# A change to a kernel

A Trainium2 kernel in Tile for eight cores. Each change is traced through the code before it is run; then its result is given, and at the end why.

## The inputs

From the reference program:

~~~python
kernel_name = 'mk_adj_preln_d2_adj_r2_fa68f9'
~~~

The reference program's inputs, by name, type and shape, before any split over the cores:

~~~text
x: bfloat16 [16, 512, 256]
adj: bfloat16 [512, 512]
L0_gnn_w_qkv: bfloat16 [256, 768]
L0_gnn_w_proj: bfloat16 [256, 256]
L0_gnn_b_proj: bfloat16 [256]
L0_gnn_ln_gamma: bfloat16 [256]
L0_gnn_ln_beta: bfloat16 [256]
L1_gnn_Wq: bfloat16 [256, 256]
L1_gnn_bq: bfloat16 [256]
L1_gnn_Wk: bfloat16 [256, 256]
L1_gnn_bk: bfloat16 [256]
L1_gnn_Wv: bfloat16 [256, 256]
L1_gnn_bv: bfloat16 [256]
L1_gnn_Wo: bfloat16 [256, 256]
L1_gnn_bo: bfloat16 [256]
~~~

## The kernel

This version passes the check below.

~~~python
import concourse.bass as bass
import concourse.tile as tile
from concourse import mybir
F32 = mybir.dt.float32
I16 = mybir.dt.int16
BF16 = mybir.dt.bfloat16
NEG = -1.0e9
ALU = mybir.AluOpType
AF = mybir.ActivationFunctionType
SCALE = 32.0 ** -0.5
EPS = 1e-5
LAG = 4
def input_shard_spec():
    return {"x": (("core_a", "core_b", "hbm"), None, None)}
def unit_list():
    us = []
    for l in range(2):
        for b in range(2):
            for hf in range(2):
                if hf == 0:
                    us += [(l, b, hf, g, kp, hp) for kp in range(2) for g in range(2) for hp in range(2)]
                else:
                    us += [(l, b, hf, g, kp, hp) for g in range(2) for kp in range(2) for hp in range(2)]
    return us
def mask_engine(l, b, hf, i):
    if (l, b, hf) == (1, 1, 1):
        return "VGVGVVVV"[i]
    return "GVGVGVGV"[i]
def kernel(tc, ins, outs):
    nc = tc.nc
    out = outs[0]
    with (
        tc.sbuf_pool(name="const", bufs=1) as cp,
        tc.sbuf_pool(name="work", bufs=2) as wp,
        tc.psum_pool(name="ps_s", bufs=2) as ps_s,
        tc.psum_pool(name="ps_o", bufs=2) as ps_o,
        tc.psum_pool(name="ps_m", bufs=2) as ps_m,
        tc.manual_schedule(engines={mybir.EngineType.PE, mybir.EngineType.Activation, mybir.EngineType.DVE, mybir.EngineType.Pool}),
    ):
        nc.scalar.preload_act_table_set("natural_log_exp_and_others")
        xs = [cp.tile([128, 4, 256], BF16, name=f"x{b}") for b in range(2)]
        xv = [ins["x"][b].rearrange("(p t) d -> p t d", t=4) for b in range(2)]
        wqkv = cp.tile([128, 2, 768], BF16, name="wqkv")
        adj = cp.tile([128, 4, 512], BF16, name="adj")
        nc.sync.dma_start(out=xs[0][:, 0:2, :], in_=xv[0][:, 0:2, :])
        nc.scalar.dma_start(out=xs[0][:, 2:4, :], in_=xv[0][:, 2:4, :])
        nc.sync.dma_start(out=wqkv[:], in_=ins["L0_gnn_w_qkv"][:].rearrange("(c p) n -> p c n", p=128))
        nc.scalar.dma_start(out=xs[1][:], in_=xv[1])
        nc.sync.dma_start(out=adj[:], in_=ins["adj"][:].rearrange("(p t) d -> p t d", t=4))
        W = {}
        for n in ("L0_gnn_w_proj", "L1_gnn_Wq", "L1_gnn_Wk", "L1_gnn_Wv", "L1_gnn_Wo"):
            W[n] = cp.tile([128, 2, 256], BF16, name="w" + n)
        bc = {}
        for n in ("L0_gnn_b_proj", "L0_gnn_ln_gamma", "L0_gnn_ln_beta", "L1_gnn_bo"):
            bc[n] = cp.tile([128, 256], BF16, name="b" + n)
        bcol, braw = {}, {}
        for n in ("L1_gnn_bq", "L1_gnn_bk", "L1_gnn_bv"):
            braw[n] = cp.tile([128, 2], BF16, name="r" + n)
            bcol[n] = cp.tile([128, 2], F32, name="c" + n)
        def ldw(n):
            nc.sync.dma_start(out=W[n][:], in_=ins[n][:].rearrange("(c p) n -> p c n", p=128))
        def ldb(n):
            nc.sync.dma_start(out=bc[n][:], in_=ins[n][:].unsqueeze(0).broadcast_to([128, 256]))
        ldb("L0_gnn_ln_beta")
        ldw("L0_gnn_w_proj")
        ldb("L0_gnn_b_proj")
        ldb("L0_gnn_ln_gamma")
        for n in ("L1_gnn_Wv", "L1_gnn_Wk", "L1_gnn_Wq"):
            ldw(n)
        for n in ("L1_gnn_bq", "L1_gnn_bk", "L1_gnn_bv"):
            nc.sync.dma_start(out=braw[n][:], in_=ins[n][:].rearrange("(c p) -> p c", p=128))
        ldw("L1_gnn_Wo")
        ldb("L1_gnn_bo")
        warmw = cp.tile([128, 512], BF16, name="warmw")
        nc.vector.memset(warmw[:], 0.0)
        ident = cp.tile([128, 128], BF16, name="ident")
        nc.gpsimd.memset(ident[:], 0.0)
        nc.gpsimd.affine_select(out=ident[:], in_=ident[:], compare_op=ALU.not_equal, fill=1.0,
                                base=0, pattern=[[-1, 128]], channel_multiplier=1)
        epsc = cp.tile([128, 1], F32, name="epsc")
        nc.gpsimd.memset(epsc[:], EPS)
        inv = cp.tile([128, 128], BF16, name="inv")
        nc.gpsimd.memset(inv[:], 1.0 / 128.0)
        vaug = {}
        for l in range(2):
            for b in range(2):
                vaug[l, b] = cp.tile([128, 4, 8, 33], BF16, name=f"vaug{l}{b}")
                nc.gpsimd.memset(vaug[l, b][:, :, :, 32:33], 1.0)
        maskU = cp.tile([128, 4, 512], I16, name="maskU")
        maskB = cp.tile([128, 4, 512], BF16, name="maskB")
        m_live = [0]
        def m_tile(shape, dt, name):
            m_live[0] += 1
            return ps_m.tile(shape, dt, name=name, tag="m")
        def m_free():
            m_live[0] -= 1
        def masks(hf):
            for kp in range(2):
                mp = m_tile([128, 2, 2, 128], BF16, "mp")
                for k2 in range(2):
                    for j in range(2):
                        nc.tensor.transpose(mp[:, k2, j, :], adj[:, 2 * hf + j, :].rearrange("p (a k) -> p a k", k=4)[:, :, 2 * kp + k2], ident[:])
                sl = (slice(None), slice(2 * kp, 2 * kp + 2), slice(hf * 256, hf * 256 + 256))
                nc.vector.tensor_scalar(maskU[sl], mp[:].rearrange("p k t a -> p k (t a)"), 0.0, -1.0, ALU.not_equal, ALU.mult)
                m_free()
                nc.vector.tensor_scalar(maskB[sl], maskU[sl], 1.0, NEG, ALU.add, ALU.mult)
                yield 0, 512
        qz = [cp.tile([128, 2, 4, 512], BF16, name=f"qz{b}") for b in range(2)]
        for b in range(2):
            nc.gpsimd.memset(qz[b][:].bitcast(F32), 0.0)
        def pad_q(l, b, hf):
            pr = pros[l, b]
            for j in range(4):
                nc.sync.dma_start(out=qz[b][32 * j:32 * j + 32, :, j, hf * 256:(hf + 1) * 256],
                                  in_=pr.qk[32 * j:32 * j + 32, 0, :, hf * 256:(hf + 1) * 256])
            pr.done.add(("qz", hf))
        def bn_steps(src, tag):
            mv = wp.tile([128, 2, 2], F32, name="mv" + tag, tag="mv", bufs=6)
            st = wp.tile([128, 2, 6], F32, name="st", tag="st", bufs=4)
            for t in range(2):
                nc.vector.bn_stats(st[:, t, :], src[:, t, :])
                yield None
            for t in range(2):
                nc.vector.bn_aggr(mv[:, t, :], st[:, t, :])
            yield mv
        def bn(src, tag):
            return list(bn_steps(src, tag))[-1]
        def rstd_of(mv, tag):
            rstd = wp.tile([128, 2], F32, name="rstd" + tag, tag="rstd", bufs=6)
            nc.scalar.activation(rstd[:], mv[:, :, 1], AF.Ln, bias=epsc[:])
            nc.scalar.activation(rstd[:], rstd[:], AF.Exp, scale=-0.5)
            return rstd
        def nmr_of(mv, rstd):
            nmr = wp.tile([128, 2], F32, name="nmr", tag="nmr", bufs=4)
            nc.vector.scalar_tensor_tensor(nmr[:], mv[:, :, 0], -1.0, rstd[:], ALU.mult, ALU.mult)
            return nmr
        class Pro:
            pass
        pros = {(l, b): Pro() for l in range(2) for b in range(2)}
        for l in range(2):
            for b in range(2):
                pr = pros[l, b]
                pr.done = set()
                pr.hT = cp.tile([128, 2, 512], BF16, name=f"hT{l}{b}")
                pr.qk = cp.tile([128, 2, 2, 512], BF16, name=f"qk{l}{b}")
        def norm_pool(X, nmr, rstd, tag):
            h = wp.tile([128, 2, 256], BF16, name="h" + tag, tag="h", bufs=4)
            for t in range(2):
                nc.gpsimd.tensor_scalar(h[:, t, :], X[:, t, :], rstd[:, t:t + 1], nmr[:, t:t + 1], ALU.mult, ALU.add)
            return h
        def norm(X, mv, rstd, tag):
            h = wp.tile([128, 2, 256], BF16, name="h" + tag, tag="h", bufs=4)
            for t in range(2):
                nc.vector.tensor_scalar(h[:, t, :], X[:, t, :], mv[:, t, 0:1], rstd[:, t:t + 1], ALU.subtract, ALU.mult)
            return h
        def hT_of(pr, h, hf, on_act=False):
            hp = m_tile([128, 2, 256], BF16, "hp")
            for t in range(2):
                for c in range(2):
                    nc.tensor.transpose(hp[:, c, t * 128:(t + 1) * 128], h[:, t, c * 128:(c + 1) * 128], ident[:])
            if on_act:
                nc.scalar.activation(pr.hT[:, :, hf * 256:(hf + 1) * 256], hp[:], AF.Relu)
            else:
                nc.vector.tensor_scalar(pr.hT[:, :, hf * 256:(hf + 1) * 256], hp[:], 0.0, None, ALU.max)
            m_free()
        def qk_of(l, b, hf, g, split=False):
            pr = pros[l, b]
            pp = m_tile([128, 2, 256], F32, "pp")
            for i, nm in enumerate("qk"):
                for c in range(2):
                    if l == 0:
                        w = wqkv[:, c, i * 256 + g * 128: i * 256 + (g + 1) * 128]
                    else:
                        w = W["L1_gnn_W" + nm][:, c, g * 128:(g + 1) * 128]
                    nc.tensor.matmul(pp[:, i, :], w, pr.hT[:, c, hf * 256:(hf + 1) * 256], start=(c == 0), stop=(c == 1))
            if not split:
                yield 1, -1
            dst = pr.qk[:, :, g, hf * 256:(hf + 1) * 256]
            if split:
                nc.scalar.copy(dst[:, 0], pp[:, 0, :])
                nc.vector.tensor_copy(dst[:, 1], pp[:, 1, :])
            elif l == 0:
                nc.vector.tensor_copy(dst, pp[:])
            else:
                for i, nm in enumerate("qk"):
                    nc.vector.tensor_scalar(dst[:, i], pp[:, i, :], bcol["L1_gnn_b" + nm][:, g:g + 1], None, ALU.add)
            m_free()
            pr.done.add(("qk", hf, g))
            if g == 1 and (l, b, hf) != (0, 0, 0):
                pad_q(l, b, hf)
        def v_of(l, b, hf):
            pr = pros[l, b]
            vp = m_tile([128, 2, 256], F32, "vp")
            for j in range(2):
                t = hf * 2 + j
                for c in range(2):
                    w = wqkv[:, c, 512:768] if l == 0 else W["L1_gnn_Wv"][:, c, :]
                    nc.tensor.matmul(vp[:, j, :], pr.hT[:, c, t * 128:(t + 1) * 128], w, start=(c == 0), stop=(c == 1))
            yield 1, -1
            dst = vaug[l, b][:, 2 * hf:2 * hf + 2, :, 0:32]
            src = vp[:].rearrange("p t (h d) -> p t h d", d=32)
            if l == 0:
                nc.vector.tensor_copy(dst, src)
            else:
                nc.scalar.copy(dst, src)
            m_free()
            pr.done.add(("v", hf))
        def pro_gen(l, b, hf, h):
            hT_of(pros[l, b], h, hf)
            yield 1, 1024
            yield from qk_of(l, b, hf, 0)
            yield 0, 1024
            yield from qk_of(l, b, hf, 1)
            yield 0, 1024
            yield from v_of(l, b, hf)
        def b2(t):
            return t[:].unsqueeze(1).broadcast_to([128, 2, 256])
        xb, x1 = {}, {}
        crow = cp.tile([128, 256], BF16, name="crow")
        bvb = cp.tile([128, 2, 128], BF16, name="bvb")
        def make_crow():
            for n in ("L1_gnn_bq", "L1_gnn_bk", "L1_gnn_bv"):
                nc.gpsimd.tensor_copy(bcol[n][:], braw[n][:])
            for c in range(2):
                nc.gpsimd.tensor_scalar(bvb[:, c, :], inv[:], 128.0, bcol["L1_gnn_bv"][:, c:c + 1], ALU.mult, ALU.mult)
            yield 2, 512
            pc = m_tile([128, 256], F32, "pc")
            for c in range(2):
                nc.tensor.matmul(pc[:], bvb[:, c, :], W["L1_gnn_Wo"][:, c, :], start=(c == 0), stop=(c == 1))
            yield 1, -1
            nc.vector.tensor_tensor(crow[:], pc[:], bc["L1_gnn_bo"][:], ALU.add)
            m_free()
        def make_xb(b):
            xb[b] = cp.tile([128, 4, 256], F32, name=f"xb{b}")
            for hf in range(2):
                nc.gpsimd.tensor_tensor(xb[b][:, 2 * hf:2 * hf + 2, :], xs[b][:, 2 * hf:2 * hf + 2, :], b2(bc["L0_gnn_ln_beta"]), ALU.add)
                yield 4, 0
        every = {(b, hf): cp.tile([128, 8, 512], BF16, name=f"every{b}{hf}") for b in range(2) for hf in range(2)}
        outv = out[:].rearrange("(r b) (p t) d -> b p r (t d)", b=2, t=4)
        def row_tiled(u):
            return u[0:3] == (0, 0, 0)
        def emit_scores(u, e):
            l, b, hf, g, kp, hp = u
            qk = pros[l, b].qk
            q0 = hf * 256
            S = ps_s.tile([128, 2, 2, 256], F32, name="S", tag="S")
            if row_tiled(u):
                for k2 in range(2):
                    kt = kp * 2 + k2
                    for j in range(2):
                        h = hp * 2 + j
                        nc.tensor.matmul(S[:, j, k2, :], qk[32 * h:32 * h + 32, 1, g, kt * 128:(kt + 1) * 128],
                                         qk[32 * h:32 * h + 32, 0, g, q0:q0 + 256],
                                         start=(k2 == 0), stop=True, skip_group_check=True)
            else:
                for k2 in range(2):
                    kt = kp * 2 + k2
                    if e == "E":
                        for j in range(2):
                            nc.tensor.matmul(S[:, k2, j, :], ident[:], maskB[:, kt, q0:q0 + 256], start=(j == 0), stop=False, skip_group_check=True)
                    nc.tensor.matmul(S[:, k2, :, :], qk[:, 1, g, kt * 128:(kt + 1) * 128],
                                     qz[b][:, g, 2 * hp:2 * hp + 2, q0:q0 + 256], start=(e != "E"), stop=True, skip_group_check=True)
            P = wp.tile([128, 2, 2, 256], BF16, name="P", tag="P", bufs=8)
            nc.scalar.activation(P[:], S[:], AF.Exp, scale=SCALE)
            return P
        def emit_mask(u, P, e):
            l, b, hf, g, kp, hp = u
            mk = maskU[:, 2 * kp:2 * kp + 2, hf * 256:(hf + 1) * 256]
            Pi = P[:].bitcast(I16)
            eng = nc.vector if e in "Vv" else nc.gpsimd
            ax = 1 if row_tiled(u) else 2
            eng.tensor_tensor(Pi, Pi, mk.unsqueeze(ax).broadcast_to([128, 2, 2, 256]), ALU.bitwise_and)
        Ot, left, oTs = {}, {}, {}
        def emit_pv(u, P):
            l, b, hf, g, kp, hp = u
            key = (l, b, hf, g)
            first = key not in Ot
            if first:
                Ot[key] = ps_o.tile([128, 2, 256], F32, name="O", tag="O")
                left[key] = 4
            O = Ot[key]
            left[key] -= 1
            for k2 in range(2):
                kt = kp * 2 + k2
                for jh in range(2):
                    h = hp * 2 + jh
                    for j in range(2):
                        nc.tensor.matmul(O[:, j, h * 33:(h + 1) * 33], (P[:, jh, k2, j * 128:(j + 1) * 128] if row_tiled(u) else P[:, k2, jh, j * 128:(j + 1) * 128]),
                                         vaug[l, b][:, kt, 4 * g + h, :],
                                         start=(first and k2 == 0 and jh == 0 and j == 0),
                                         stop=(left[key] == 0 and k2 == 1), skip_group_check=True)
            return finish_g(key, O) if left[key] == 0 else None
        def finish_g(key, O):
            l, b, hf, g = key
            rz = wp.tile([128, 2, 4], F32, name="rz", tag="rz")
            Ov = O[:, :, 0:132].rearrange("p q (h d) -> p q h d", d=33)
            nc.vector.reciprocal(rz[:], Ov[:, :, :, 32])
            osb = wp.tile([128, 2, 128], BF16, name="osb", tag="osb", bufs=3)
            nc.vector.tensor_tensor(osb[:].rearrange("p q (h d) -> p q h d", d=32), Ov[:, :, :, 0:32],
                                    rz[:].unsqueeze(3).broadcast_to([128, 2, 4, 32]), ALU.mult)
            yield 1, 256
            op = m_tile([128, 256], BF16, "op")
            for j in range(2):
                nc.tensor.transpose(op[:, j * 128:(j + 1) * 128], osb[:, j, :], ident[:])
            if (l, b, hf) not in oTs:
                oTs[l, b, hf] = wp.tile([128, 2, 256], BF16, name=f"oT{l}{b}{hf}", tag="oT")
                fin = False
            else:
                fin = True
            oT = oTs[l, b, hf]
            nc.vector.tensor_copy(oT[:, g, :], op[:])
            m_free()
            if not fin:
                return
            yield 1, 1536 if l == 0 else 1024
            w = W["L0_gnn_w_proj"] if l == 0 else W["L1_gnn_Wo"]
            pr = m_tile([128, 2, 256], F32, "pr")
            for j in range(2):
                if l == 0:
                    nc.tensor.matmul(pr[:, j, :], inv[:], bc["L0_gnn_b_proj"][:], start=True, stop=False)
                for c in range(2):
                    nc.tensor.matmul(pr[:, j, :], oT[:, c, j * 128:(j + 1) * 128], w[:, c, :], start=(l == 1 and c == 0), stop=(c == 1))
            if l == 0:
                yield from epi0(b, hf, pr)
            else:
                yield from epi1(b, hf, pr)
        def epi0(b, hf, pr):
            t0 = 2 * hf
            tag = f"e{b}{hf}"
            yield 1, 0
            mv = bn(pr, tag)
            yield 1, 0
            rstd = rstd_of(mv, tag)
            xo = wp.tile([128, 2, 256], F32, name="xo" + tag, tag="xo")
            nc.vector.tensor_tensor(xo[:], pr[:], xb[b][:, t0:t0 + 2, :], ALU.add)
            yield 1, 0
            nmr = nmr_of(mv, rstd)
            z = wp.tile([128, 2, 256], BF16, name="z" + tag, tag="z")
            for t in range(2):
                nc.scalar.activation(z[:, t, :], pr[:, t, :], AF.Identity, bias=nmr[:, t:t + 1], scale=rstd[:, t:t + 1])
            m_free()
            yield 2, 0
            nc.vector.tensor_tensor(z[:], z[:], b2(bc["L0_gnn_ln_gamma"]), ALU.mult)
            X1 = cp.tile([128, 2, 256], F32, name=f"x1_{b}{hf}")
            nc.gpsimd.tensor_tensor(X1[:], z[:], xo[:], ALU.add)
            x1[b, hf] = X1
            yield 2, 0
            mv = bn(X1, tag)
            yield 1, 0
            rstd = rstd_of(mv, tag)
            yield 1, 0
            h = norm_pool(X1, nmr_of(mv, rstd), rstd, tag)
            add(pro_gen(1, b, hf, h), now[0] + 2, 32 + 16 * b, 512)
            yield 6, 0
            nc.gpsimd.tensor_tensor(X1[:], X1[:], b2(crow), ALU.add)
        def epi1(b, hf, pr):
            yield 1, -1
            fin = wp.tile([128, 2, 256], BF16, name=f"fin{b}{hf}", tag="fin")
            nc.vector.tensor_tensor(fin[:], pr[:], x1[b, hf][:], ALU.add)
            m_free()
            ev = every[b, hf]
            with tc.collective(replica_groups=[list(range(8))], shared_outs=[ev[:]], sems=1) as cc:
                (recv,) = cc.sems
                inc = cc.remote_dma_broadcast_einops(ev[:], fin[:].rearrange("p t d -> p (t d)"), remote_sem=recv, repeat="R p f -> S p R f")
                cc.wait_inc(recv, inc, acquire=[ev[:]])
            nc.sync.dma_start(out=outv[b][:, :, hf * 512:(hf + 1) * 512], in_=ev[:])
        active = []
        now = [0]
        def add(gen, at, deadline, m=0):
            active.append([at, gen, deadline, m])
        def advance(e, slot):
            try:
                d, e[3] = next(e[1])
                e[0] = slot + d
            except StopIteration:
                active.remove(e)
        def run_fillers(slot, pe):
            while True:
                ready = [e for e in active if e[0] <= slot and (e[3] <= 0 or (pe > 0 and m_live[0] < 2))]
                if not ready:
                    return
                e = min(ready, key=lambda e: (max(e[3], 1) if e[3] <= 0 else 2, e[3] if e[3] <= 0 else 0, e[2]))
                pe -= e[3] > 0
                advance(e, slot)
        def next_chunk(slot):
            ready = [e for e in active if e[0] <= slot and e[3] > 0]
            if m_live[0] >= 2 or not ready:
                return 0
            return min(ready, key=lambda e: e[2])[3]
        def force(done, what, slot):
            while what not in done:
                ready = [e for e in active if e[3] <= 0 or m_live[0] < 2]
                e = min(ready, key=lambda e: e[2])
                print("forced", what, "at", slot)
                advance(e, slot)
        def seq(*gens):
            first = True
            for g in gens:
                if not first:
                    yield 0, 1024
                first = False
                yield from g
        def warm(n):
            wt = m_tile([128, 512], F32, "warm")
            m_free()
            for i in range(n):
                nc.tensor.matmul(wt[:], warmw[:, 0:128], warmw[:], start=True, stop=True)
        P0 = pros[0, 0]
        warm(8)
        X = [[xs[b][:, 2 * hf:2 * hf + 2, :] for hf in range(2)] for b in range(2)]
        mv0 = bn(X[0][0], "00")
        r0 = rstd_of(mv0, "00")
        mv1 = bn(X[0][1], "01")
        h0 = norm(X[0][0], mv0, r0, "00")
        r1 = rstd_of(mv1, "01")
        hT_of(P0, h0, 0)
        h1 = norm(X[0][1], mv1, r1, "01")
        b10 = bn_steps(X[1][0], "10")
        next(b10)
        for _ in qk_of(0, 0, 0, 0, True):
            pass
        next(b10)
        for _ in qk_of(0, 0, 0, 1, True):
            pass
        hT_of(P0, h1, 1, True)
        mv10 = next(b10)
        def pro0b1():
            r10 = rstd_of(mv10, "10")
            b11 = bn_steps(X[1][1], "11")
            next(b11)
            yield 1, 0
            h = norm_pool(X[1][0], nmr_of(mv10, r10), r10, "10")
            next(b11)
            mv11 = next(b11)
            yield 1, 0
            r11 = rstd_of(mv11, "11")
            yield 1, 0
            h2 = norm_pool(X[1][1], nmr_of(mv11, r11), r11, "11")
            yield 1, 512
            yield from pro_gen(0, 1, 0, h)
            yield 0, 512
            yield from pro_gen(0, 1, 1, h2)
        add(make_xb(0), 4, 12)
        add(make_xb(1), 20, 26)
        add(seq(masks(0), v_of(0, 0, 0), qk_of(0, 0, 1, 0), qk_of(0, 0, 1, 1), v_of(0, 0, 1), masks(1)), 0, 0, 512)
        add(pro0b1(), 1, 14)
        add(make_crow(), 12, 40)
        units = unit_list()
        Ps = {}
        E = [mask_engine(u[0], u[1], u[2], i % 8) for i, u in enumerate(units)]
        for s in range(len(units) + LAG):
            now[0] = s
            if s < len(units):
                u = units[s]
                for hf in {u[2], u[4]}:
                    force(pros[u[0], u[1]].done, ("qk", hf, u[3]), s)
                if not row_tiled(u):
                    force(pros[u[0], u[1]].done, ("qz", u[2]), s)
                Ps[s] = emit_scores(u, E[s])
            run_fillers(s, 0)
            if 0 < s <= len(units) and E[s - 1] != "E":
                emit_mask(units[s - 1], Ps[s - 1], E[s - 1])
            if s >= LAG:
                u = units[s - LAG]
                force(pros[u[0], u[1]].done, ("v", u[4]), s)
                gen = emit_pv(u, Ps.pop(s - LAG))
                if gen is not None:
                    add(gen, s, -1)
            run_fillers(s, 1 if s >= 4 else 2)
        s = len(units) + LAG
        while active:
            s += 1
            run_fillers(s, 8)
~~~

## The check

Each version is built for the chip and then run in the instruction-level simulator with its race detector on. The run must end, and the outputs must be finite and agree with the reference within bounds. A version can fail by a data race, a semaphore race, a deadlock, NaN or inf, wrong values, a read of memory that it has not written, or a refusal by the build. The simulator fills memory that was never written with NaN and refuses most reads of bytes that still belong to an earlier tile. Tile gives a tile its slot at its first write; tiles of one tag take their slots in the order in which the code first writes them, while other ready work may be reordered; a deadlock over slots is found when the kernel is built. The race detector takes semaphore waits and drains, with what follows from them, as order. Queue order serves between TensorE's matmuls and transposes, except in the row-tile case below; on another engine it does not order a compute instruction's write after an earlier compute instruction's read, whatever the distance. It also counts as data races, when nothing orders them, two engines on one PSUM bank and 32-partition quadrant, reads included; two matmuls from different row tiles of one tiling mode into one bank and quadrant; and two Pool instructions in which different Q7 cores both read or both write the same 16 partitions, the cores being counted from each operand's start partition. A wait on an engine's compute instruction covers its earlier compute instructions. Most reads of SBUF or PSUM bytes last written under another tensor's name are refused, padding included.

## Change 1, to the kernel above

~~~diff
--- before.py
+++ after.py
@@ -207,12 +207,12 @@
             pr.done.add(("v", hf))
         def pro_gen(l, b, hf, h):
             hT_of(pros[l, b], h, hf)
-            yield 1, 1024
+            yield (1 if (l, b, hf) == (1, 0, 1) else 2), 1024
             yield from qk_of(l, b, hf, 0)
             yield 0, 1024
+            yield from v_of(l, b, hf)
+            yield 0, 1024
             yield from qk_of(l, b, hf, 1)
-            yield 0, 1024
-            yield from v_of(l, b, hf)
         def b2(t):
             return t[:].unsqueeze(1).broadcast_to([128, 2, 256])
         xb, x1 = {}, {}
@@ -312,7 +312,7 @@
             m_free()
             if not fin:
                 return
-            yield 1, 1536 if l == 0 else 1024
+            yield 2, 1536 if l == 0 else 1024
             w = W["L0_gnn_w_proj"] if l == 0 else W["L1_gnn_Wo"]
             pr = m_tile([128, 2, 256], F32, "pr")
             for j in range(2):
~~~

### Trace

1. The diff, hunk by hunk.
 - `pro_gen`, first yield: the pause after `hT_of` becomes 2 slots, except for (1,0,1), where it stays 1.
 - `pro_gen`, body: `v_of` moves before `qk_of(..., 1)`. Tag "m" tiles vp and pp, `vaug`, `pr.qk`, and `pad_q` into `qz` are touched.
 - `finish_g`: the pause before the projection becomes 2, which moves tile `pr` (tag "m") and the whole of `epi0`/`epi1`.
 - No shape, operand or semaphore changes.

2. Shapes and engines are unaltered, so legality and space close at once. What moves is the emission order, decided in Python by `active`, `m_live` and `force`. Two facts matter. `qz` is marked only by `if g == 1 ...: pad_q(l, b, hf)`, now after `v_of`. `force` ignores the slot field `e[0]`: `ready = [e for e in active if e[3] <= 0 or m_live[0] < 2]`, smallest deadline first.

3. First slots (budget 2 before slot 4, then 1). The `seq` generator, deadline 0, wins the budget:
 - slot 0: masks(0), both kp; slot 1: end of masks, then v(0,0,0) matmuls; slots 2 and 3: qk of half 1, g0 and g1.
 - slot 4: `pad_q(0,0,1)`, then v matmuls; slots 5 and 6: masks(1); slot 7: the empty last step.
 Is maskU late for unit 8, whose mask is emitted at slot 9? No: it is written by slot 6, and nothing there changed.

4. `pro0b1`, deadline 14, reaches `yield 1, 512` at slot 4 and wins its first budget at slot 8: `hT_of`, then `yield 2`, so ready at 10.
 - slot 9: unit 5 closes (0,0,0,g0); its `finish_g` emits osb, next at 10. The budget goes unused.
 - slot 10: that `finish_g`, deadline -1, takes the budget and ends.
 - slot 11: unit 7 closes g1, osb emitted; `pro0b1` emits qk g0 matmuls.
 - slot 12: qk g0 is copied out; `make_crow` does its Pool steps and yields 2, 512 (ready at 14); `finish_g` g1 emits its transposes and yields 2, 1536 (ready at 14).
 - slot 13: `pro0b1` emits v matmuls.
 - slot 14: v is copied; `finish_g` takes the budget, writes `pr` (`m_live` 1) and enters `epi0`, next at 15. `make_crow` gets nothing.
 - slot 15: `epi0` does `bn`, next at 16. Unit 11 closes (0,0,1,g0), next at 16 with 256. The budget goes to `pro0b1` (14 against 40): qk g1 matmuls, `m_live` 2. Its copy and `pad_q(0,1,0)` are due at 16.

5. Slot 16: unit 16 is (0,1,0,0,0,0). Does it find its operands? `("qk",0,0)` is marked, but `force(pros[...].done, ("qz", u[2]), s)` runs before `run_fillers(16, 0)`, and `("qz",0)` is absent. So `force` loops. With `m_live` 2, the ready entries are xb1 (26), `pro0b1` (14) and `epi0` (-1). `min` takes `epi0`.

6. How far does `epi0` go? All its later yields carry 0, so it stays ready, and the slot delays do not count. After its `m_free()` the (0,0,1,g0) entry is ready too, also at -1, but `epi0` stands earlier in `active` and `min` returns the first. The forced steps are rstd and xo; z; X1; bn; rstd; `norm_pool` and `add(pro_gen(1, 0, 0, h))`; past `yield 6, 0`; then `nc.gpsimd.tensor_tensor(X1[:], X1[:], b2(crow), ALU.add)`. Only afterwards do the (0,0,1,g0) entry and `pro0b1` advance and mark qz.

7. Who writes `crow` before that read? Its only writer is `nc.vector.tensor_tensor(crow[:], pc[:], ...)` in `make_crow`, which still stands at its 512 yield, with `pc` not even emitted. No memset covers `crow`. Dependencies follow emission order, so the later write cannot serve this read. With the old order, qk g0 goes at slot 9 and g1 at 11, qz is marked at 12, and no force occurs at 16.

8. Remaining places. Reads of `vaug` and `pr.qk` stay guarded by `force`. xb[0] was written at slots 4 and 8, before the xo read. Tag "m" stays within two live tiles, as `ready` requires. The forced steps are still ordered by dependencies, so no race appears there.

9. Forecast: the certain fault, on every schedule, is the Pool read of `crow` before any write to it. NaN in X1 would be its consequence, but the unwritten read is met first.

Verdict before the run: it reads memory that it has not written, or goes out of bounds (chance of passing: 4 in 100).

### Result

The version read memory that it had not written, or went out of bounds.

~~~text
concourse.bass_interp.WorkerFailure: Worker process crashed during simulation: 1 (exit code 1), 2 (exit code 1), 3 (exit code 1), 4 (exit code 1), 5 (exit code 1), 6 (exit code 1), 7 (exit code 1), 8 (exit code 1)
Worker 1 raised RuntimeError: Attempt to read data for sbuf tensor crow_181 (id: 45) accessed memory that's uninitialized
(The other workers' errors are in this exception's `raised`, and on stderr.)
~~~

## Trying a fix

Step 7 found this fault: `crow_181` (id 45), which worker 1 reads uninitialized, is the `crow` tile that the forced `epi0` adds on Pool at slot 16 while `make_crow` still waits for filler budget. The repair can emit `crow` before that force; slot 9, whose budget step 4 leaves unused, can serve.

~~~diff
--- before.py
+++ after.py
@@ -445,5 +445,5 @@
         add(seq(masks(0), v_of(0, 0, 0), qk_of(0, 0, 1, 0), qk_of(0, 0, 1, 1), v_of(0, 0, 1), masks(1)), 0, 0, 512)
         add(pro0b1(), 1, 14)
-        add(make_crow(), 12, 40)
+        add(make_crow(), 7, 40)
         units = unit_list()
         Ps = {}
~~~

Started at 7, `make_crow` fills `bcol` and `bvb`, takes the idle budget of slot 9 with `m_live` 0, and writes `crow` at slot 10, before `finish_g` allocates its tile. The force at 16 then reads a written tile, and both reorderings stay. The remaining risk is the hand count of slots, or a later forced step that exposes another order; `xb[1]` is complete by 24, before layer 0 of batch 1 needs it. Chance of passing: 87 in 100.

The patched version was refused by the build.

~~~text
(TensorTensor: I-286)Source Kernel "test_kernel:timed_kernel"File "kernel.py",line 272 [ERROR] [NCC_EBIR039] Integer operation bitwise_and with dtype int16 not supported on Pool engine - This operation/dtype combination is not supported on Pool engine. Bitwise ops (and, or, xor, not) are only supported on DVE for 32-bit integers. abs_value_int is a unary op and not valid for TensorTensor.
~~~

### A second try, on top of the first

The run shows a second fault: the build now refuses a `TensorTensor`, and no unwritten read of `crow` is reported. `NCC_EBIR039` names `bitwise_and` with dtype int16 on the Pool engine, at line 272 of `kernel.py`. Only `emit_mask` issues `ALU.bitwise_and`; its operands are `P[:].bitcast(I16)` and the I16 tile `maskU`, and `nc.gpsimd` takes it for each "G" of `mask_engine`, unit 0 first. Neither change 1 nor the first patch touches those lines, so a cause in the change cannot be recounted. The repair must keep this operation off Pool. Units marked "V" already issue the identical instruction through `nc.vector`, so choosing that engine inside `emit_mask` covers every unit and leaves values and emission slots alone.

~~~diff
--- before.py
+++ after.py
@@ -268,7 +268,6 @@
             mk = maskU[:, 2 * kp:2 * kp + 2, hf * 256:(hf + 1) * 256]
             Pi = P[:].bitcast(I16)
-            eng = nc.vector if e in "Vv" else nc.gpsimd
             ax = 1 if row_tiled(u) else 2
-            eng.tensor_tensor(Pi, Pi, mk.unsqueeze(ax).broadcast_to([128, 2, 2, 256]), ALU.bitwise_and)
+            nc.vector.tensor_tensor(Pi, Pi, mk.unsqueeze(ax).broadcast_to([128, 2, 2, 256]), ALU.bitwise_and)
         Ot, left, oTs = {}, {}, {}
         def emit_pv(u, P):
~~~

No bitwise operation remains on Pool, so the quoted refusal has no instruction left. Each mask stands at its old place in the emission order and depends only on earlier-emitted work, so a cycle on the vector queue is not expected, and no tile is added. The message also mentions 32-bit integers on DVE; if the build means that int16 is refused there too, this patch falls short. Exact raw 16-bit streams on the vector engine make that less likely. Chance of passing: 82 in 100.

The patched version passed the check.

The last try passes: with crow emitted earlier and every mask on the vector engine, neither fault is met; the patched version was not run on a chip. All of change 1 stays, which is one reordering and two longer pauses rather than two reorderings; sharing the masks between Pool and vector is given up. The kernel above passes with the same Pool `bitwise_and`. `force` still ignores slots, so the crow order rests on slot counts.

## Why change 1 failed

The rule comes from the code and the message: emission order fixes which write a read sees. A chip would add leftover SBUF bytes into X1, which `epi1` outputs: harm by the code, not run. Before the change qz was marked at slot 12, so nothing was forced at 16 and `epi0` kept its pauses.

The second rule comes from the build: a bitwise operation on int16 is not accepted on Pool, while the passing run shows that the vector engine may carry it. Nothing in the change protected or broke those lines. The kernel above issues the same Pool instruction and is stated to pass, and the printed lines do not explain that difference.

The trace in hindsight. Steps 4 to 7 decided it, and they hold: the recount gives the same slots, with g=1 matmuls at 15, the missing `("qz", 0)` at 16, `m_live` 2, and `epi0` chosen at -1 over 14 and 26. The tie at -1 after `m_free()` does go to `epi0`, which stands earlier in `active`. The comparison slots 9, 11 and 12 for the kernel before the change also recount. The message settles that the `crow` read is the fault met first; the NaN that step 9 called a consequence was not reached. The idle budget of slot 9 in step 4 is what the first patch used. Step 2 closed legality because shapes and engines are unaltered; the refusal of the Pool mask came from lines that the change left alone, and the patched version moves them. No step rested on left-out lines.

To carry over. When a change reorders or delays chunks in a generator scheduler like this one, replay the slots up to each `force` and check which other entry it drives early, and whether every buffer that entry reads already has its write emitted.
